# A change to a kernel

A Trainium2 kernel in raw Bass. Each change is traced through the code before it is run; then its result is given, and at the end why.

## The inputs

From the reference program:

~~~python
kernel_name = 'mk_cond_resid_d4_seqx_r4_b38c88'
~~~

The reference program's inputs, by name, type and shape:

~~~text
x: float32 [128, 64, 256]
cond_1024: float32 [128, 256]
itok_BxS_2_50255: int32 [128, 64]
L0_cond_W_z: float32 [256, 256]
L0_cond_U_z: float32 [256, 256]
L0_cond_C_z: float32 [256, 256]
L0_cond_b_z: float32 [256]
L0_cond_W_r: float32 [256, 256]
L0_cond_U_r: float32 [256, 256]
L0_cond_C_r: float32 [256, 256]
L0_cond_b_r: float32 [256]
L0_cond_W: float32 [256, 256]
L0_cond_U: float32 [256, 256]
L0_cond_C: float32 [256, 256]
L0_cond_b: float32 [256]
L1_cond_time_maa_k: float32 [256]
L1_cond_time_maa_r: float32 [256]
L1_cond_w_recept: float32 [256, 256]
L1_cond_w_key: float32 [16, 256, 512]
L1_cond_w_value: float32 [16, 512, 256]
L2_cond_W: float32 [256, 512]
L2_cond_b: float32 [256]
L2_cond_alpha: float32 [256]
L3_cond_Wx: float32 [256, 256]
L3_cond_Wh: float32 [256, 256]
L3_cond_b: float32 [256]
~~~

## The kernel

This version passes the check below. Parts that the changes do not touch are left out, as marked.

~~~python
import numpy as np
from contextlib import ExitStack
import concourse.bass as bass
import concourse.mybir as mybir
F32 = mybir.dt.float32
F32R = mybir.dt.float32r
I32 = mybir.dt.int32
ALU = mybir.AluOpType
ACT = mybir.ActivationFunctionType
AX = mybir.AxisListType
P = 128
B, T, D = 128, 64, 256
K = D // P
W = K * B
NP = T // 2
E, F = 16, 512
C = B * T // E
FT = F // P
ST = C // P
NSLOT = E * C
HASH = 5099 % E
NVEC = 8
V_BZ, V_BR, V_BH, V_MK, V_MR, V_B2, V_AL, V_B3 = range(NVEC)
C_R, C_Z, C_H = range(3)
U_R, U_Z, U_H, L2_H, L3_H = range(5)
S_R, S_Z, S_H, S_REC, S_L2, S_L3 = range(6)
HI, LO = 0, 1
AHEAD = 4
EARLY = 2
def wait_past(eng, sem, count):
    if not isinstance(count, int) or count > 0:
        eng.wait_ge(sem, count)
def exists(m, end=NP, start=0):
    return not isinstance(m, int) or start <= m < end
def build(nc, x, cond, ids, cmats, mats, smats, vecs, w_key, w_value, out, rows, yrows):
    with ExitStack() as ctx:
        scope = [ctx]
        def sb(name, shape, dt=F32):
            return scope[0].enter_context(nc.sbuf_tensor(name, shape, dt))
        def sem(name):
            return ctx.enter_context(nc.semaphore(name))
        bank = [ctx.enter_context(nc.psum_tensor(f"bank{i}", [P, 512], F32)) for i in range(8)]
        def pair_of(bk):
            return bk[:, :].rearrange("p (o s b) -> p o s b", o=K, s=2)
        xs = sb("xs", [P, (T + 1) * W])
# ... lines 46 to 52 stand in the diff
        idx = sb("idx", [P, 4], I32)
        wkv = sb("wkv", [P, 2, 2, K * F])
        ein = sb("ein", [P, 2, ST, D])
        rr = sb("rr", [P, 2, 2 * W])
        dx2 = sb("dx2", [P, 2 * W])
        xr = sb("xr", [P, 2 * W])
        xrs = sb("xrs", [P, 2, 2, K, B], F32R)
        with ExitStack() as phase:
# ... lines 61 to 66 stand in the diff
            count = sb("count", [P, E * T])
            total, before = sb("total", [P, E]), sb("before", [P, E])
            lower = sb("lower", [P, P])
            id_i = sb("id_i", [P, T], I32)
            ef, pos, keep, slot_f = (sb(n, [P, T]) for n in ("ef", "pos", "keep", "slot_f"))
        scope[0] = ctx
        wkr = sb("wkr", [P, 2, 2, K, F], F32R)
        wvr = sb("wvr", [P, 2, 2, FT, D], F32R)
        with ExitStack() as phase:
            scope[0] = phase
            wsrc = sb("wsrc", [P, 6, K, D])
            v2 = sb("v2", [P, 3, K, 2, B])
            xsp = sb("xsp", [P, 2, 2, 2, K, B], F32R)
            h = sb("h", [P, 2, W])
            rg = sb("rg", [P, K, B])
            zg = sb("zg", [P, K, B])
            hh = sb("hh", [P, K, B])
# ... lines 84 to 91 stand in the diff
            hrel = sb("hrel", [P, 2, C])
            hsq = sb("hsq", [P, C])
            hidr = sb("hidr", [P, 2, FT, C], F32R)
            yo = sb("yo", [P, 2, ST, D])
        with ExitStack() as phase:
            scope[0] = phase
            yrow = sb("yrow", [P, 4, D])
            x2s = sb("x2s", [P, 2, 2, K, B], F32R)
            x3s = sb("x3s", [P, 2, 2, K, B], F32R)
            h2 = sb("h2", [P, 2, W])
# ... lines 102 to 111 stand in the diff
        ws_hi, ws_lo = sem("ws_hi"), sem("ws_lo")
        x_hi, x_lo = sem("x_hi"), sem("x_lo")
        h_ready = sem("h_ready")
        proj_mm = [sem(f"proj_mm_{g}") for g in "rzh"]
        cond_in = [sem(f"cond_in_{g}") for g in "rzh"]
        r_mm, z_mm, c_mm = sem("r_mm"), sem("z_mm"), sem("c_mm")
        r_sig, z_sig, c_tanh = sem("r_sig"), sem("z_sig"), sem("c_tanh")
# ... lines 119 to 125 stand in the diff
        einT_mm, ein_hi, ein_lo = sem("einT_mm"), sem("ein_hi"), sem("ein_lo")
        h_mm, rel_ready, sq_ready = sem("h_mm"), sem("rel_ready"), sem("sq_ready")
        hid_hi, hid_lo = sem("hid_hi"), sem("hid_lo")
        o_mm, o_ready = sem("o_mm"), sem("o_ready")
        y_out = [sem("y_out0"), sem("y_out1")]
        idy_ready = sem("idy_ready")
        gath = [sem(f"gath{i}") for i in range(4)]
        dx2_ready, xr_ready, xr_hi, xr_lo = sem("dx2_ready"), sem("xr_ready"), sem("xr_hi"), sem("xr_lo")
        rec_mm, rec_sig, yT_mm, ry_ready = sem("rec_mm"), sem("rec_sig"), sem("yT_mm"), sem("ry_ready")
        x2_ready, x2_hi, x2_lo = sem("x2_ready"), sem("x2_hi"), sem("x2_lo")
        x3_ready, x3_hi, x3_lo = sem("x3_ready"), sem("x3_hi"), sem("x3_lo")
        x2_used, x3_used = sem("x2_used"), sem("x3_used")
        h2_ready, h3_ready, hl_ready = sem("h2_ready"), sem("h3_ready"), sem("hl_ready")
        g_mm, g_sig, gz_ready, pre_ready = sem("g_mm"), sem("g_sig"), sem("gz_ready"), sem("pre_ready")
# ... lines 140 to 145 stand in the diff
            return bass.ds(t * W + W, W)
        def pair(n, before=0):
            return bass.ds(n * 2 * W + (1 - before) * W, 2 * W)
        def half(k):
            return slice(k * B, (k + 1) * B)
        def split_of(tile):
            return lambda c, k: tile[:, c, :, k, :]
        block = ctx.enter_context(nc.Block())
        @block.sync
# ... lines 155 to 173 stand in the diff
            def load_kv(e, u):
                sp.dma_start(wkv[:, u, 0, :], w_key[:, bass.ds(e * K * F, K * F)]).then_inc(kv_in[u], 16)
                sp.dma_start(wkv[:, u, 1, :], w_value[:, bass.ds(e * FT * D, FT * D)]).then_inc(kv_in[u], 16)
            def load_rows(e, u):
                sp.dma_start(ein[:, u, :, :],
                             rows[bass.ds(e * C, C), :].rearrange("(s p) d -> p s d", p=P)).then_inc(ein_in[u], 16)
            def store(e, u):
                sp.wait_ge(o_ready, (e + 1) * 2)
                sp.dma_start(yrows[bass.ds(e * C, C), :].rearrange("(s p) d -> p s d", p=P),
# ... lines 183 to 190 stand in the diff
                for u in range(2):
                    sp.wait_ge(w_lo, (2 * n + u - 1) * 2)
                    load_kv(2 * n + u, u)
                    sp.wait_ge(einT_mm, (2 * n + u - 1) * K)
# ... lines 195 to 198 left out
            with sp.Fori(0, NP) as n:
                sp.wait_ge(out_ready, n + 1)
                sp.dma_start(out[:, bass.ds(n * 2 * W, 2 * W)], xs[:, pair(n)]).then_inc(stored, 16)
            sp.wait_ge(stored, 16 * NP)
        @block.tensor
        def _(pe):
            gates = [bank[0:2], bank[2:4], bank[4:6]]
            MISC, TR = bank[6], bank[7]
            def prod32(dst, w, rhs, start):
                for o in range(K):
                    for k in range(K):
# ... lines 210 to 215 stand in the diff
                    mm = pe.matmul(pair_of(bk)[:, o, :, :], wr[:, m, a, k, o * P:(o + 1) * P], rhs(b, k),
                                   start=(o, k, a, b) == (0, 0, HI, HI), stop=False, skip_group_check=True)
                return mm
# ... lines 219 to 226 stand in the diff
                    pe.wait_ge(total_ready, 1)
                    pe.matmul(MISC[:, 0:E], lower[:, :], total[:, :], start=True, stop=True).then_inc(before_mm, 1)
            def turn_rows(t):
                pe.wait_ge(xk_ready, t + 1)
# ... lines 231 to 234 left out
            def pair_a(n, q):
                xn = split_of(xsp[:, 1 - q, :, :, :, :])
                for s in range(2):
                    t = 2 * n + s
                    pe.wait_ge(h_ready, t + 1)
                    more = exists(n + 1)
                    for g, (m, done) in enumerate(((U_R, r_mm), (U_Z, z_mm), (U_H, c_mm))):
                        if s == 0:
                            pe.wait_ge(cond_in[g], n + 1)
                        if g == 2:
                            if more and s == 0:
                                pe.wait_ge(x_lo, n + 2)
                                prod_split(gates[0][1 - q], S_R, xn, 0, 4)
                            if more and s == 1:
                                prod_split(gates[1][1 - q], S_Z, xn, 6, 10)
                            pe.wait_ge(rh_ready, t + 1)
                        rhs = (lambda k: rg[:, k, :]) if g == 2 else (lambda k: h[:, s, half(k)])
                        prod32(step_of(gates[g][q], s), wm[:, m, :, :], rhs, False).then_inc(done, 1)
                    if more and s == 0:
                        prod_split(gates[0][1 - q], S_R, xn, 4).then_inc(proj_mm[0], 1)
                        prod_split(gates[1][1 - q], S_Z, xn, 0, 6)
# ... lines 256 to 261 stand in the diff
            for g, m in enumerate((S_R, S_Z, S_H)):
                pe.wait_ge(ws_lo, g + 1)
                prod_split(gates[g][0], m, split_of(xsp[:, 0, :, :, :, :])).then_inc(proj_mm[g], 1)
            pe.wait_ge(um_in, 16)
            pe.wait_ge(v_ready, 3)
            pair_a(0, 0)
            pair_a(1, 1)
            with pe.Fori(1, NP // 2 - 1) as i:
                pair_a(2 * i, 0)
                pair_a(2 * i + 1, 1)
# ... lines 272 to 282 stand in the diff
                wait_past(pe, ein_lo, e * K)
                for k in range(K):
# ... lines 285 to 287 left out
            def hidden(e, u):
                pe.wait_ge(ein_lo, (e + 1) * K)
                pe.wait_ge(w_lo, e * 2 + 1)
# ... lines 291 to 309 left out
            def experts(i, last=False):
                for u in range(2):
                    hidden(2 * i + u, u)
# ... lines 313 to 327 stand in the diff
                    pe.wait_ge(gath[2 * q + s], count * 16)
                    for k in range(K):
                        mm = pe.transpose(Y[q][:, s * W + k * B:s * W + (k + 1) * B],
                                          yrow[:, 2 * q + s, k * P:(k + 1) * P], ident[:, :])
                mm.then_inc(yT_mm, 1)
            def proj2(n, q):
                pe.wait_ge(x2_lo, n + 1)
                prod_split(G[q], S_L2, split_of(x2s)).then_inc(x2_used, 1)
# ... lines 336 to 344 left out
            def pair_c(n, q, i):
# ... lines 346 to 352 left out
                    step3(2 * n - 3, q, 1)
                if exists(n):
# ... lines 355 to 365 stand in the diff
                pair_c(2 * i, 0, i)
                pair_c(2 * i + 1, 1, i)
            for n in range(NP - AHEAD, NP + 2):
                pair_c(n, n % 2, n // 2)
        @block.scalar
        def _(act):
# ... lines 372 to 387 stand in the diff
            def row_out(t, u, sent):
# ... lines 389 to 395 stand in the diff
                                                            (zg, ACT.Sigmoid, z_mm, z_sig),
                                                            (hh, ACT.Tanh, c_mm, c_tanh))):
                        act.wait_ge(mm, t + 1)
                        act.activation(dst[:, :, :], pair_of(gates[g][q])[:, :, s, :], f).then_inc(done, 1)
# ... lines 400 to 443 stand in the diff
                    act.wait_ge(einT_mm, e * K + k + 1)
                    if k == 0:
                        wait_past(act, h_mm, e * FT)
                    act.activation(einr[:, HI, k, :], TT[k][:, :], ACT.Copy).then_inc(ein_hi, 1)
            def expert(e, u, sent, last=False):
# ... lines 449 to 456 left out
                for j in range(2):
                    act.activation(yo[:, u, 2 * j:2 * j + 2, :].rearrange("p s d -> p (s d)"),
                                   OB[2 * u + j][:, :], ACT.Copy).then_inc(o_ready, 1)
# ... lines 460 to 462 left out
            with act.Fori(1, E // 2 - 1) as i:
                expert(2 * i, 0, i)
# ... lines 465 to 471 stand in the diff
                wait_past(act, x2_used, n)
                act.activation(flat(x2s, HI), xs[:, pair(n)], ACT.Copy).then_inc(x2_hi, 1)
            def high_x3(n):
# ... lines 475 to 477 left out
                act.activation(flat(x3s, HI), xs[:, pair(n)], ACT.Copy).then_inc(x3_hi, 1)
            def gate2(t, q, s):
                act.wait_ge(g_mm, t + 1)
                for k in range(K):
                    a = act.activation(g2[:, half(k)], pair_of(G[q])[:, k, s, :], ACT.Sigmoid,
                                       bias=vec[:, V_B2, k:k + 1])
# ... lines 484 to 487 left out
            def state3(t, q, s, n):
                act.wait_ge(p3_mm, t + 1)
                wait_past(act, out_ready, n - 1)
                for k in range(K):
                    a = act.activation(h3[:, 2 * q + s, half(k)], pair_of(Q[q])[:, k, s, :], ACT.Tanh,
                                       bias=vec[:, V_B3, k:k + 1])
                a.then_inc(h3_ready, 1)
            def pair_c(n, q):
# ... lines 496 to 498 left out
                    gate2(2 * n, q, 0)
                if exists(n - 2):
# ... lines 501 to 507 stand in the diff
                if exists(n):
                    gate2(2 * n + 1, q, 1)
                if exists(n + 2):
                    high_x2(n + 2)
# ... lines 512 to 518 stand in the diff
                pair_c(2 * i, 0)
                pair_c(2 * i + 1, 1)
            for n in range(NP - AHEAD, NP + 2):
                pair_c(n, n % 2)
        @block.vector
        def _(dve):
            gates = [bank[0:2], bank[2:4], bank[4:6]]
            MISC = bank[6]
            dve.memset(zeros[:, :], 0.0).then_inc(zeros_set, 1)
            dve.memset(h[:, 0, :], 0.0).then_inc(h_ready, 1)
            chain = [0]
            def link(ins):
                chain[0] += 1
                ins.then_inc(route_step, 1)
                dve.wait_ge(route_step, chain[0])
            def route():
# ... lines 535 to 540 left out
                link(dve.tensor_tensor(onehot[:, :, :], eidx[:, :, :],
                                       ef[:, :].unsqueeze(1).broadcast_to([P, E, T]), ALU.is_equal))
                dve.wait_ge(consts, 2)
                link(dve.tensor_tensor_scan(count[:, :], carry[:, :], onehot[:, :, :].rearrange("p e t -> p (e t)"),
                                            0.0, ALU.mult, ALU.add))
# ... lines 546 to 563 stand in the diff
                dve.wait_ge(ws_hi, m + 1)
                low(wr[:, m, LO, :, :], wsrc[:, m, :, :], wr[:, m, HI, :, :], ws_lo)
            def low_x(n, q):
                dve.wait_ge(x_hi, n + 1)
# ... lines 568 to 587 stand in the diff
                                  ALU.add).then_inc(cond_in[g], 1)
            for g in range(3):
                add_cond(g, 0, 0)
            low_x(1, 1)
            def mix(t, u):
                dve.wait_ge(dx_ready, t + 1)
                wait_past(dve, tr_mm, t)
                for k in range(K):
# ... lines 596 to 619 stand in the diff
                    dve.tensor_tensor(hn, c, wh[:, :], ALU.subtract).then_inc(h_ready, 1)
                    if exists(n + 1):
                        if s == 0:
                            add_cond(0, n + 1, 1 - q)
                        else:
                            add_cond(1, n + 1, 1 - q)
# ... lines 626 to 667 stand in the diff
                    dve.wait_ge(ein_hi, e * K + k + 1)
                    low(einr[:, LO, k, :], TT[k][:, :], einr[:, HI, k, :], ein_lo)
# ... lines 670 to 687 left out
            expert(E - 1, last=True)
            Y = bank[6:8]
            dve.wait_ge(y_out[0], 16 * (E // 2))
# ... lines 691 to 696 stand in the diff
                dve.tensor_tensor(rr[:, q, :], Y[q][:, :], rr[:, q, :], ALU.mult).then_inc(ry_ready, 1)
            def low_x2(n):
                dve.wait_ge(x2_hi, n + 1)
                low(flat(x2s, LO), xs[:, pair(n)], flat(x2s, HI), x2_lo)
# ... lines 701 to 706 left out
            def inner(t):
# ... lines 708 to 711 left out
                dve.tensor_tensor(pre[:, :], gz[:, :], hl[:, :], ALU.add).then_inc(pre_ready, 1)
            def add_h2(t, s):
                dve.wait_ge(h2_ready, t + 2)
                dve.tensor_tensor(xs[:, at(t)], xs[:, at(t)], h2[:, s, :], ALU.add).then_inc(x3_ready, 1)
            def pair_c(n, q):
                if exists(n - 1):
                    low_x3(n - 1)
                if exists(n):
# ... lines 720 to 731 stand in the diff
                if exists(n + 2):
                    low_x2(n + 2)
# ... lines 734 to 745 left out
        def _(pool):
# ... lines 747 to 762 left out
            def step_a(t, u):
                own_wait()
                pool.wait_ge(h_ready, t + 2)
                pool.tensor_tensor(xs[:, at(t)], xs[:, at(t)], h[:, 1 - u, :], ALU.add).then_inc(x1_ready, 1)
                own_wait()
                pool.wait_ge(x1_ready, t + 1)
                wait_past(pool, xk_ready, t - 1)
                pool.tensor_tensor(dx[:, u, :], xs[:, at(t - 1)], xs[:, at(t)], ALU.subtract).then_inc(dx_ready, 1)
            def scatter(t, u, sent):
                wait_past(pool, scat[u], sent * 16)
                pool.tensor_copy(idx[:, u:u + 1], slot_i[:, bass.ds(t, 1)]).then_inc(idx_ready, 1)
                pool.wait_ge(idx_ready, t + 1)
                pool.wait_ge(row_ready, t + 1)
# ... lines 776 to 802 stand in the diff
                wait_past(pool, o_mm, e - 1)
                for j, wide in enumerate((wkr, wvr)):
                    part = [wide[:, u, c, :, :].rearrange("p a b -> p (a b)") for c in (HI, LO)]
                    pool.sem_inc(pool_paced, 1)
                    pool.tensor_copy(part[HI], wkv[:, u, j, :]).then_inc(w_hi, 1)
                    pool.wait_ge(w_hi, e * 2 + j + 1)
                    pool.tensor_tensor(part[LO], wkv[:, u, j, :], part[HI].bitcast(F32), ALU.subtract).then_inc(w_lo, 1)
            pool.wait_ge(w_lo, 2)
# ... lines 811 to 823 left out
            def add_y(n, q):
                pool.wait_ge(ry_ready, n + 1)
                if exists(n + 1):
                    pool.wait_ge(dx2_ready, n + 2)
                pool.sem_inc(pool_paced, 1)
                pool.tensor_tensor(xs[:, pair(n)], xs[:, pair(n)], rr[:, q, :], ALU.add).then_inc(x2_ready, 1)
            def add_h3(n, q):
                own_wait()
                pool.wait_ge(h3_ready, 2 * n + 3)
                pool.tensor_tensor(xs[:, pair(n)], xs[:, pair(n)],
# ... lines 834 to 842 stand in the diff
                        gather(n + 4, q, s, i + 2)
                if exists(n - 2):
                    add_h3(n - 2, q)
            pool.wait_ge(y_out[0], 16 * (E // 2))
            pool.wait_ge(y_out[1], 16 * (E // 2))
# ... lines 848 to 856 left out
def kernel(x, cond_1024, itok_BxS_2_50255, L0_cond_W_z, L0_cond_U_z, L0_cond_C_z, L0_cond_b_z, L0_cond_W_r,
# ... lines 858 to 864 left out
    cmats = [L0_cond_C_r, L0_cond_C_z, L0_cond_C]
# ... lines 866 to 890 left out
~~~

## The check

Each version is built for the chip and then run in the instruction-level simulator with its race detector on. The run must end, and the outputs must be finite and agree with the reference within bounds. A version can fail by a data race, a semaphore race, a deadlock, NaN or inf, wrong values, a read of memory that it has not written, or a refusal by the build. The simulator fills memory that was never written with NaN and refuses most reads of bytes that still belong to an earlier tile.

## Change 1, to the kernel above

~~~diff
--- before.py
+++ after.py
@@ -46,7 +46,6 @@
         wm = sb("wm", [P, 5, K, D])
         wr = sb("wr", [P, 6, 2, K, D], F32R)
         vec = sb("vec", [P, NVEC, K])
-        leak = sb("leak", [P, K])
         leak_t = sb("leak_t", [P, W])
         ident = sb("ident", [P, P])
         slot_i = sb("slot_i", [P, T], I32)
@@ -61,6 +60,7 @@
             scope[0] = phase
             wc = sb("wc", [P, 3, K, D])
             zeros = sb("zeros", [P, D])
+            warm = sb("warm", [P, 1])
             onehot = sb("onehot", [P, E, T])
             eidx = sb("eidx", [P, E, T])
             carry = sb("carry", [P, E * T])
@@ -84,8 +84,7 @@
             wh = sb("wh", [P, W])
             dx = sb("dx", [P, 2, W])
             xk = sb("xk", [P, W])
-            row = sb("row", [P, 2, D])
-            warm = sb("warm", [P, 1])
+            row = sb("row", [P, 4, D])
         with ExitStack() as phase:
             scope[0] = phase
             einr = sb("einr", [P, 2, K, C], F32R)
@@ -102,10 +101,12 @@
             h3 = sb("h3", [P, 4, W])
             g2 = sb("g2", [P, W])
             gz, pre, hl = sb("gz", [P, W]), sb("pre", [P, W]), sb("hl", [P, W])
-        x_in, c_in, id_in = sem("x_in"), sem("c_in"), sem("id_in")
-        cm_in, um_in, ws_in, wrest_in = sem("cm_in"), sem("um_in"), sem("ws_in"), sem("wrest_in")
+        x0_in, x_in, c_in, id_in = sem("x0_in"), sem("x_in"), sem("c_in"), sem("id_in")
+        cm_in = [sem(f"cm_in_{g}") for g in "rzh"]
+        um_in, ws_in, wrest_in = sem("um_in"), sem("ws_in"), sem("wrest_in")
         zfill, zeros_set = sem("zfill"), sem("zeros_set")
         consts, const_step, warmed = sem("consts"), sem("const_step"), sem("warmed")
+        leak_ready = sem("leak_ready")
         route_step = sem("route_step")
         total_ready, before_mm, slots_ready = sem("total_ready"), sem("before_mm"), sem("slots_ready")
         v_mm, v_ready = sem("v_mm"), sem("v_ready")
@@ -119,7 +120,7 @@
         rh_ready, wh_ready, ph_ready = sem("rh_ready"), sem("wh_ready"), sem("ph_ready")
         x1_ready, dx_ready, xk_ready = sem("x1_ready"), sem("dx_ready"), sem("xk_ready")
         tr_mm, row_ready, idx_ready = sem("tr_mm"), sem("row_ready"), sem("idx_ready")
-        scat = [sem("scat0"), sem("scat1")]
+        scat = [sem(f"scat{i}") for i in range(4)]
         kv_in = [sem("kv_in0"), sem("kv_in1")]
         ein_in = [sem("ein_in0"), sem("ein_in1")]
         w_hi, w_lo = sem("w_hi"), sem("w_lo")
@@ -140,6 +141,11 @@
         p3_mm, out_ready, stored = sem("p3_mm"), sem("out_ready"), sem("stored")
         pool_paced = sem("pool_paced")
         FIRST = 4
+        row_slots = range(4)
+        def loads_of(n):
+            if isinstance(n, int) and n < FIRST:
+                return 16
+            return (n - (FIRST - 2)) * 16
         ZPARTS = 4
         ZR = NSLOT // ZPARTS
         def at(t):
@@ -155,19 +161,17 @@
         def _(sp):
             sp.dma_start(xs[:, 0:W], cond).then_inc(c_in, 16)
             sp.dma_start(vec[:, :, :], vecs).then_inc(c_in, 16)
-            sp.dma_start(xs[:, pair(0)], x[:, 0:2 * W]).then_inc(x_in, 16)
+            sp.dma_start(xs[:, pair(0)], x[:, 0:2 * W]).then_inc(x0_in, 16)
             sp.dma_start(wsrc[:, 0:3, :, :], smats[:, 0:3, :, :]).then_inc(ws_in, 16)
             sp.dma_start(wm[:, U_R:U_H + 1, :, :], mats[:, U_R:U_H + 1, :, :]).then_inc(um_in, 16)
-            for n in range(1, FIRST):
-                sp.wait_ge(x_in, n * 16)
-                sp.dma_start(xs[:, pair(n)], x[:, n * 2 * W:(n + 1) * 2 * W]).then_inc(x_in, 16)
+            sp.dma_start(xs[:, W + 2 * W:W + FIRST * 2 * W], x[:, 2 * W:FIRST * 2 * W]).then_inc(x_in, 16)
             sp.wait_ge(zeros_set, 1)
             for i in range(ZPARTS):
                 sp.dma_start(rows[i * ZR:(i + 1) * ZR, :].rearrange("(p s) d -> p s d", p=P),
                              zeros[:, :].unsqueeze(1).broadcast_to([P, ZR // P, D])).then_inc(zfill, 16)
             sp.dma_start(yrows[NSLOT:NSLOT + 1, :], zeros[0:1, :]).then_inc(zfill, 16)
             with sp.Fori(FIRST, NP) as n:
-                sp.wait_ge(x_in, n * 16)
+                sp.wait_ge(x_in, loads_of(n) - 16)
                 sp.dma_start(xs[:, pair(n)], x[:, bass.ds(n * 2 * W, 2 * W)]).then_inc(x_in, 16)
             sp.dma_start(wsrc[:, 3:6, :, :], smats[:, 3:6, :, :]).then_inc(wrest_in, 16)
             sp.dma_start(wm[:, L2_H:L3_H + 1, :, :], mats[:, L2_H:L3_H + 1, :, :]).then_inc(wrest_in, 16)
@@ -183,8 +187,8 @@
                              yo[:, u, :, :]).then_inc(y_out[u], 16)
             load_kv(0, 0)
             load_kv(1, 1)
-            sp.wait_ge(scat[0], 16 * NP)
-            sp.wait_ge(scat[1], 16 * NP)
+            for u in row_slots:
+                sp.wait_ge(scat[u], 16 * (T // 4))
             load_rows(0, 0)
             load_rows(1, 1)
             with sp.Fori(1, E // 2) as n:
@@ -210,6 +214,10 @@
                         mm = pe.matmul(dst(o), w[:, k, o * P:(o + 1) * P], rhs(k),
                                        start=start and o == 0 and k == 0, stop=k == K - 1, skip_group_check=True)
                 return mm
+            def receptance(n, bk):
+                pe.wait_ge(xr_lo, n + 1)
+                wait_past(pe, rec_sig, n)
+                prod_split(bk, S_REC, split_of(xrs)).then_inc(rec_mm, 1)
             def prod_split(bk, m, rhs, first=0, last=6 * K):
                 passes = [(o, k, a, b) for o in range(K) for k in range(K) for a, b in ((HI, HI), (HI, LO), (LO, HI))]
                 for o, k, a, b in passes[first:last]:
@@ -219,8 +227,8 @@
             def step_of(bk, s):
                 return lambda o: pair_of(bk)[:, o, s, :]
             pe.wait_ge(c_in, 32)
-            pe.wait_ge(cm_in, 16)
             for g, m in enumerate((C_R, C_Z, C_H)):
+                pe.wait_ge(cm_in[m], 16)
                 prod32(lambda o: gates[g][1][:, half(o)], wc[:, m, :, :], lambda k: xs[:, half(k)], True).then_inc(v_mm, 1)
                 if g == 0:
                     pe.wait_ge(consts, 4)
@@ -256,6 +264,8 @@
                     if more and s == 1:
                         prod_split(gates[1][1 - q], S_Z, xn, 10).then_inc(proj_mm[1], 1)
                         prod_split(gates[2][1 - q], S_H, xn).then_inc(proj_mm[2], 1)
+                    if isinstance(t, int) and t == T - 2:
+                        receptance(0, MISC)
                     if exists(t - 1, end=T):
                         turn_rows(t - 1)
             pe.wait_ge(x_lo, 1)
@@ -272,11 +282,6 @@
             pair_a(NP - 2, 0)
             pair_a(NP - 1, 1)
             turn_rows(T - 1)
-            REC = bank[4]
-            def receptance(n):
-                pe.wait_ge(xr_lo, n + 1)
-                wait_past(pe, rec_sig, n)
-                prod_split(REC, S_REC, split_of(xrs)).then_inc(rec_mm, 1)
             TT, HB, OB = bank[0:2], bank[2:4], bank[4:8]
             def turn_in(e, u, n):
                 pe.wait_ge(ein_in[u], (n + 1) * 16)
@@ -313,15 +318,14 @@
                     if not (last and u):
                         turn_in(2 * i + u + 1, 1 - u, i + u)
                     project(2 * i + u, u)
-            for n in range(EARLY):
-                receptance(n)
+            receptance(1, MISC)
             turn_in(0, 0, 0)
             pe.wait_ge(rec_sig, EARLY)
             experts(0)
             with pe.Fori(1, E // 2 - 1) as i:
                 experts(i)
             experts(E // 2 - 1, last=True)
-            G, Q, Y = bank[0:2], bank[2:4], bank[6:8]
+            G, Q, REC, Y = bank[0:2], bank[2:4], bank[4], bank[6:8]
             def turn_y(n, q, count):
                 wait_past(pe, ry_ready, n - 1)
                 for s in range(2):
@@ -355,11 +359,12 @@
                     step2(2 * n + 1, q, 1)
                 if exists(n - 1):
                     proj3(n - 1, 1 - q)
-                if exists(n + 3, start=EARLY):
-                    receptance(n + 3)
+                if exists(n + 3, start=EARLY + 1):
+                    receptance(n + 3, REC)
                 if exists(n - 1):
                     step3(2 * n - 2, 1 - q, 0)
             pe.wait_ge(o_ready, E * 2)
+            receptance(EARLY, REC)
             for n in range(-AHEAD, 4):
                 pair_c(n, n % 2, n // 2)
             with pe.Fori(2, NP // 2 - 2) as i:
@@ -372,16 +377,20 @@
             def own_wait():
                 act.wait_ge(zeros_set, 1)
             act.dma_start(id_i[:, :], ids).then_inc(id_in, 16)
-            act.dma_start(wc[:, :, :, :], cmats).then_inc(cm_in, 16)
+            for m in (C_R, C_Z, C_H):
+                act.dma_start(wc[:, m, :, :], cmats[:, m, :, :]).then_inc(cm_in[m], 16)
             act.wait_ge(zeros_set, 1)
             act.activation(warm[:, :], zeros[:, 0:1], ACT.Sigmoid).then_inc(warmed, 1)
             gates = [bank[0:2], bank[2:4], bank[4:6]]
-            TR = bank[7]
+            MISC, TR = bank[6], bank[7]
             def split_matrix(m):
                 act.activation(wr[:, m, HI, :, :], wsrc[:, m, :, :], ACT.Copy).then_inc(ws_hi, 1)
             def split_x(n, q):
                 own_wait()
-                act.wait_ge(x_in, (n + 1) * 16)
+                if isinstance(n, int) and n == 0:
+                    act.wait_ge(x0_in, 16)
+                else:
+                    act.wait_ge(x_in, loads_of(n))
                 wait_past(act, proj_mm[2], n - 1)
                 act.activation(xsp[:, q, HI, :, :, :].rearrange("p s k b -> p (s k b)"),
                                xs[:, pair(n)], ACT.Copy).then_inc(x_hi, 1)
@@ -389,7 +398,37 @@
                 act.wait_ge(tr_mm, t + 1)
                 wait_past(act, scat[u], sent * 16)
                 act.activation(row[:, u, :], TR[:, 0:D], ACT.Copy).then_inc(row_ready, 1)
-            def pair_a(n, q):
+            def split_first(j):
+                if j == 0:
+                    act.wait_ge(slots_ready, 1)
+                    act.wait_ge(zfill, 16 * (ZPARTS + 1))
+                    act.wait_ge(kv_in[0], 32)
+                act.activation((wkr, wvr)[j][:, 0, HI, :, :].rearrange("p a b -> p (a b)"), wkv[:, 0, j, :], ACT.Copy)\
+                   .then_inc(w_hi, 1)
+            def high_xr(n):
+                act.wait_ge(xr_ready, n + 1)
+                wait_past(act, rec_mm, n)
+                act.activation(xrs[:, HI, :, :, :].rearrange("p s k b -> p (s k b)"), xr[:, :], ACT.Copy)\
+                   .then_inc(xr_hi, 1)
+            def receptance(n, q, bk):
+                act.wait_ge(rec_mm, n + 1)
+                act.activation(rr[:, q, :].rearrange("p (s k b) -> p k s b", s=2, k=K), pair_of(bk), ACT.Sigmoid)\
+                   .then_inc(rec_sig, 1)
+            def spare(t):
+                if t == T - 8:
+                    act.wait_ge(wrest_in, 32)
+                if T - 8 <= t < T - 5:
+                    split_matrix(3 + t - (T - 8))
+                if t == T - 5:
+                    split_first(0)
+                if t == T - 4:
+                    high_xr(0)
+                if t == T - 3:
+                    split_first(1)
+                if t == T - 1:
+                    receptance(0, 0, MISC)
+                    high_xr(1)
+            def pair_a(n, q, i):
                 for s in range(2):
                     t = 2 * n + s
                     for g, (dst, f, mm, done) in enumerate(((rg, ACT.Sigmoid, r_mm, r_sig),
@@ -400,44 +439,32 @@
                         if g == 1 and s == 0 and exists(n + 2):
                             split_x(n + 2, q)
                     if exists(t - 1, end=T):
-                        row_out(t - 1, 1 - s, n - 1 + s)
+                        row_out(t - 1, (2 * q + s - 1) % 4, i - 1 if q == s == 0 else i)
+                    if isinstance(t, int):
+                        spare(t)
             split_x(0, 0)
             act.wait_ge(ws_in, 16)
             for m in range(3):
                 split_matrix(m)
+            act.wait_ge(c_in, 32)
+            for g, v in enumerate((V_BR, V_BZ, V_BH)):
+                act.wait_ge(v_mm, g + 1)
+                for k in range(K):
+                    a = act.activation(v2[:, g, k, :, :],
+                                       gates[g][1][:, half(k)].unsqueeze(1).broadcast_to([P, 2, B]),
+                                       ACT.Identity, bias=vec[:, v, k:k + 1])
+                a.then_inc(v_ready, 1)
             split_x(1, 1)
-            pair_a(0, 0)
-            pair_a(1, 1)
-            with act.Fori(1, NP // 2 - 1) as i:
-                pair_a(2 * i, 0)
-                pair_a(2 * i + 1, 1)
-            act.wait_ge(wrest_in, 32)
-            split_matrix(3)
-            pair_a(NP - 2, 0)
-            split_matrix(4)
-            split_matrix(5)
-            pair_a(NP - 1, 1)
-            row_out(T - 1, 1, NP - 1)
-            REC = bank[4]
-            act.wait_ge(slots_ready, 1)
-            act.wait_ge(v_ready, 3)
-            act.wait_ge(zfill, 16 * (ZPARTS + 1))
-            act.wait_ge(kv_in[0], 32)
-            for j, wide in enumerate((wkr, wvr)):
-                act.activation(wide[:, 0, HI, :, :].rearrange("p a b -> p (a b)"), wkv[:, 0, j, :], ACT.Copy)\
-                   .then_inc(w_hi, 1)
-            def flat(t, c):
-                return t[:, c, :, :, :].rearrange("p s k b -> p (s k b)")
-            def high_xr(n):
-                act.wait_ge(xr_ready, n + 1)
-                act.activation(flat(xrs, HI), xr[:, :], ACT.Copy).then_inc(xr_hi, 1)
-            def receptance(n, q):
-                act.wait_ge(rec_mm, n + 1)
-                act.activation(rr[:, q, :].rearrange("p (s k b) -> p k s b", s=2, k=K), pair_of(REC), ACT.Sigmoid)\
-                   .then_inc(rec_sig, 1)
-            for n in range(EARLY):
-                high_xr(n)
-                receptance(n, n % 2)
+            for n in range(4):
+                pair_a(n, n % 2, n // 2)
+            with act.Fori(2, NP // 2 - 2) as i:
+                pair_a(2 * i, 0, i)
+                pair_a(2 * i + 1, 1, i)
+            for n in range(NP - 4, NP):
+                pair_a(n, n % 2, n // 2)
+            row_out(T - 1, 3, T // 4 - 1)
+            receptance(1, 1, MISC)
+            high_xr(2)
             TT, HB, OB = bank[0:2], bank[2:4], bank[4:8]
             def split_in(e):
                 for k in range(K):
@@ -465,7 +492,9 @@
                 expert(2 * i + 1, 1, i)
             expert(E - 2, 0, E // 2 - 1)
             expert(E - 1, 1, E // 2 - 1, last=True)
-            G, Q = bank[0:2], bank[2:4]
+            G, Q, REC = bank[0:2], bank[2:4], bank[4]
+            def flat(t, c):
+                return t[:, c, :, :, :].rearrange("p s k b -> p (s k b)")
             def high_x2(n):
                 own_wait()
                 act.wait_ge(x2_ready, n + 1)
@@ -501,7 +530,7 @@
                     state3(2 * n - 4, q, 0, n - 2)
                 if exists(n):
                     state2(2 * n, 0)
-                if exists(n + 3, start=EARLY):
+                if exists(n + 3, start=AHEAD - 1):
                     high_xr(n + 3)
                 if exists(n - 2):
                     state3(2 * n - 3, q, 1, n - 2)
@@ -512,7 +541,7 @@
                 if exists(n):
                     state2(2 * n + 1, 1)
                 if exists(n + 3, start=EARLY):
-                    receptance(n + 3, 1 - q)
+                    receptance(n + 3, 1 - q, REC)
             for n in range(-AHEAD, 4):
                 pair_c(n, n % 2)
             with act.Fori(2, NP // 2 - 2) as i:
@@ -546,18 +575,24 @@
                 count3 = count[:, :].rearrange("p (e t) -> p e t", t=T)
                 dve.tensor_copy(total[:, :], count3[:, :, T - 1:T].rearrange("p e t -> p (e t)"))\
                    .then_inc(total_ready, 1)
-            def place():
+            def place(part):
                 count3 = count[:, :].rearrange("p (e t) -> p e t", t=T)
-                dve.wait_ge(before_mm, 1)
-                link(dve.tensor_copy(before[:, :], MISC[:, 0:E]))
-                link(dve.tensor_tensor(count3, count3, before[:, :].unsqueeze(2).broadcast_to([P, E, T]), ALU.add))
-                link(dve.tensor_tensor(count3, count3, onehot[:, :, :], ALU.mult))
-                link(dve.tensor_reduce(pos[:, :], count3.rearrange("p e t -> p t e"), AX.X, ALU.add))
-                link(dve.tensor_single_scalar(keep[:, :], pos[:, :], float(C), ALU.is_le))
-                link(dve.tensor_scalar(slot_f[:, :], ef[:, :], float(C), float(-1 - NSLOT), ALU.mult, ALU.add))
-                link(dve.tensor_tensor(slot_f[:, :], slot_f[:, :], pos[:, :], ALU.add))
-                link(dve.tensor_tensor(slot_f[:, :], slot_f[:, :], keep[:, :], ALU.mult))
-                dve.tensor_scalar(slot_i[:, :], slot_f[:, :], float(NSLOT), None, ALU.add).then_inc(slots_ready, 1)
+                if part == 0:
+                    dve.wait_ge(before_mm, 1)
+                    link(dve.tensor_copy(before[:, :], MISC[:, 0:E]))
+                    link(dve.tensor_tensor(count3, count3, before[:, :].unsqueeze(2).broadcast_to([P, E, T]),
+                                           ALU.add))
+                if part == 1:
+                    link(dve.tensor_tensor(count3, count3, onehot[:, :, :], ALU.mult))
+                if part == 2:
+                    link(dve.tensor_reduce(pos[:, :], count3.rearrange("p e t -> p t e"), AX.X, ALU.add))
+                if part == 3:
+                    link(dve.tensor_single_scalar(keep[:, :], pos[:, :], float(C), ALU.is_le))
+                    link(dve.tensor_scalar(slot_f[:, :], ef[:, :], float(C), float(-1 - NSLOT), ALU.mult, ALU.add))
+                    link(dve.tensor_tensor(slot_f[:, :], slot_f[:, :], pos[:, :], ALU.add))
+                    link(dve.tensor_tensor(slot_f[:, :], slot_f[:, :], keep[:, :], ALU.mult))
+                    dve.tensor_scalar(slot_i[:, :], slot_f[:, :], float(NSLOT), None, ALU.add)\
+                       .then_inc(slots_ready, 1)
             def low(dst, src, high, done):
                 dve.tensor_tensor(dst, src, high.bitcast(F32), ALU.subtract).then_inc(done, 1)
             def low_matrix(m):
@@ -568,20 +603,13 @@
                 f = [xsp[:, q, c, :, :, :].rearrange("p s k b -> p (s k b)") for c in (HI, LO)]
                 low(f[LO], xs[:, pair(n)], f[HI], x_lo)
             route()
-            place()
             low_x(0, 0)
+            place(0)
             for m in range(3):
                 low_matrix(m)
-            dve.wait_ge(c_in, 32)
-            for g, v in enumerate((V_BR, V_BZ, V_BH)):
-                dve.wait_ge(v_mm, g + 1)
-                for k in range(K):
-                    a = dve.tensor_scalar(v2[:, g, k, :, :],
-                                          gates[g][1][:, half(k)].unsqueeze(1).broadcast_to([P, 2, B]),
-                                          vec[:, v, k:k + 1], None, ALU.add)
-                a.then_inc(v_ready, 1)
-            dve.wait_ge(v_ready, 3)
             def add_cond(g, n, q):
+                if isinstance(n, int) and n == 0:
+                    dve.wait_ge(v_ready, g + 1)
                 dve.wait_ge(proj_mm[g], n + 1)
                 bk = gates[g][q]
                 dve.tensor_tensor(bk[:, :], bk[:, :], v2[:, g, :, :, :].rearrange("p k s b -> p (k s b)"),
@@ -596,24 +624,55 @@
                     a = dve.scalar_tensor_tensor(xk[:, half(k)], dx[:, u, half(k)], vec[:, V_MK, k:k + 1],
                                                  xs[:, bass.ds(t * W + W + k * B, B)], ALU.mult, ALU.add)
                 a.then_inc(xk_ready, 1)
+            def low_first(j):
+                part = [(wkr, wvr)[j][:, 0, c, :, :].rearrange("p a b -> p (a b)") for c in (HI, LO)]
+                dve.wait_ge(w_hi, j + 1)
+                low(part[LO], wkv[:, 0, j, :], part[HI], w_lo)
+            def mix_r(n):
+                dve.wait_ge(dx2_ready, n + 1)
+                wait_past(dve, xr_lo, n)
+                xr3, dx3 = (v[:, :].rearrange("p (s k b) -> p s k b", s=2, k=K) for v in (xr, dx2))
+                x3 = xs[:, pair(n)].rearrange("p (s k b) -> p s k b", s=2, k=K)
+                for k in range(K):
+                    a = dve.scalar_tensor_tensor(xr3[:, :, k, :], dx3[:, :, k, :], vec[:, V_MR, k:k + 1],
+                                                 x3[:, :, k, :], ALU.mult, ALU.add)
+                a.then_inc(xr_ready, 1)
+            def low_xr(n):
+                dve.wait_ge(xr_hi, n + 1)
+                f = [xrs[:, c, :, :, :].rearrange("p s k b -> p (s k b)") for c in (HI, LO)]
+                low(f[LO], xr[:, :], f[HI], xr_lo)
+            def spare(t):
+                if t < 3:
+                    place(t + 1)
+                if t == 4:
+                    dve.tensor_scalar(leak_t[:, :].rearrange("p (k b) -> p k b", k=K),
+                                      vec[:, V_AL, :].unsqueeze(2).broadcast_to([P, K, B]), -1.0, 1.0,
+                                      ALU.mult, ALU.add).then_inc(leak_ready, 1)
+                if T - 8 <= t < T - 5:
+                    low_matrix(3 + t - (T - 8))
+                if t == T - 5:
+                    mix_r(0)
+                if t == T - 4:
+                    low_first(0)
+                if t == T - 3:
+                    low_xr(0)
+                if t == T - 2:
+                    mix_r(1)
+                    low_first(1)
             def pair_a(n, q):
                 for s in range(2):
                     t = 2 * n + s
                     hp, hn = h[:, s, :], h[:, 1 - s, :]
+                    r, z, c = (g[:, :, :].rearrange("p k b -> p (k b)") for g in (rg, zg, hh))
                     dve.wait_ge(h_ready, t + 1)
                     dve.wait_ge(r_sig, t + 1)
-                    r = rg[:, :, :].rearrange("p k b -> p (k b)")
-                    dve.tensor_tensor(r, r, hp, ALU.mult)\
-                       .then_inc(rh_ready, 1)
-                    z = zg[:, :, :].rearrange("p k b -> p (k b)")
+                    dve.tensor_tensor(r, r, hp, ALU.mult).then_inc(rh_ready, 1)
                     dve.wait_ge(z_sig, t + 1)
                     dve.scalar_tensor_tensor(wh[:, :], z, 1.0, hp, ALU.subtract, ALU.mult).then_inc(wh_ready, 1)
                     if exists(t - 1, end=T):
                         mix(t - 1, 1 - s)
                     dve.wait_ge(c_tanh, t + 1)
-                    c = hh[:, :, :].rearrange("p k b -> p (k b)")
-                    dve.tensor_tensor(c, z, c, ALU.mult)\
-                       .then_inc(ph_ready, 1)
+                    dve.tensor_tensor(c, z, c, ALU.mult).then_inc(ph_ready, 1)
                     dve.wait_ge(wh_ready, t + 1)
                     dve.wait_ge(ph_ready, t + 1)
                     wait_past(dve, x1_ready, t)
@@ -626,42 +685,26 @@
                             add_cond(2, n + 1, 1 - q)
                     if s == 0 and exists(n + 2):
                         low_x(n + 2, q)
-            pair_a(0, 0)
-            link(dve.tensor_scalar(leak[:, :], vec[:, V_AL, :], -1.0, 1.0, ALU.mult, ALU.add))
-            dve.tensor_copy(leak_t[:, :].rearrange("p (k b) -> p k b", k=K),
-                            leak[:, :].unsqueeze(2).broadcast_to([P, K, B])).then_inc(v_ready, 1)
-            pair_a(1, 1)
-            with dve.Fori(1, NP // 2 - 1) as i:
+                    if isinstance(t, int):
+                        spare(t)
+            for n in range(4):
+                pair_a(n, n % 2)
+            with dve.Fori(2, NP // 2 - 2) as i:
                 pair_a(2 * i, 0)
                 pair_a(2 * i + 1, 1)
-            low_matrix(3)
-            pair_a(NP - 2, 0)
-            low_matrix(4)
-            low_matrix(5)
-            pair_a(NP - 1, 1)
-            mix(T - 1, 1)
-            for j, wide in enumerate((wkr, wvr)):
-                part = [wide[:, 0, c, :, :].rearrange("p a b -> p (a b)") for c in (HI, LO)]
-                dve.wait_ge(w_hi, j + 1)
-                low(part[LO], wkv[:, 0, j, :], part[HI], w_lo)
-            def flat(t, c):
-                return t[:, c, :, :, :].rearrange("p s k b -> p (s k b)")
-            def mix_r(n):
-                wait_past(dve, xr_lo, n)
-                dve.wait_ge(dx2_ready, n + 1)
-                xr3, dx3 = (v[:, :].rearrange("p (s k b) -> p s k b", s=2, k=K) for v in (xr, dx2))
-                x3 = xs[:, pair(n)].rearrange("p (s k b) -> p s k b", s=2, k=K)
-                for k in range(K):
-                    a = dve.scalar_tensor_tensor(xr3[:, :, k, :], dx3[:, :, k, :], vec[:, V_MR, k:k + 1],
-                                                 x3[:, :, k, :], ALU.mult, ALU.add)
-                a.then_inc(xr_ready, 1)
-            def low_xr(n):
-                dve.wait_ge(xr_hi, n + 1)
-                low(flat(xrs, LO), xr[:, :], flat(xrs, HI), xr_lo)
-            mix_r(0)
-            for n in range(EARLY):
-                low_xr(n)
-                mix_r(n + 1)
+            for n in range(NP - 4, NP):
+                pair_a(n, n % 2)
+            t = T - 1
+            dve.wait_ge(h_ready, t + 2)
+            dve.tensor_tensor(xs[:, at(t)], xs[:, at(t)], h[:, 0, :], ALU.add).then_inc(x1_ready, 1)
+            dve.wait_ge(x1_ready, t + 1)
+            dve.wait_ge(xk_ready, t - 1)
+            dve.tensor_tensor(dx[:, 1, :], xs[:, at(t - 1)], xs[:, at(t)], ALU.subtract).then_inc(dx_ready, 1)
+            mix(t, 1)
+            low_xr(1)
+            mix_r(2)
+            low_xr(2)
+            mix_r(3)
             TT = bank[0:2]
             def low_in(e):
                 for k in range(K):
@@ -691,6 +734,8 @@
             dve.wait_ge(y_out[1], 16 * (E // 2))
             dve.tensor_copy(h2[:, 1, :], xs[:, 0:W]).then_inc(h2_ready, 1)
             dve.tensor_copy(h3[:, 3, :], xs[:, 0:W]).then_inc(h3_ready, 1)
+            def flat(t, c):
+                return t[:, c, :, :, :].rearrange("p s k b -> p (s k b)")
             def gate_y(n, q):
                 dve.wait_ge(yT_mm, n + 1)
                 dve.wait_ge(rec_sig, n + 1)
@@ -720,12 +765,15 @@
                     inner(2 * n)
                 if exists(n + 2):
                     gate_y(n + 2, q)
+                if isinstance(n, int) and n + 2 == 0:
+                    dve.wait_ge(ry_ready, 1)
+                    dve.tensor_tensor(xs[:, pair(0)], xs[:, pair(0)], rr[:, 0, :], ALU.add).then_inc(x2_ready, 1)
                 if exists(n):
                     add_h2(2 * n, 0)
                     decay(2 * n + 1, 1)
-                if exists(n + 3, start=EARLY):
+                if exists(n + 3, start=AHEAD - 1):
                     low_xr(n + 3)
-                if exists(n + 4, start=EARLY + 1):
+                if exists(n + 4, start=AHEAD):
                     mix_r(n + 4)
                 if exists(n):
                     inner(2 * n + 1)
@@ -776,27 +824,34 @@
                 pool.sem_inc(pool_paced, 1)
                 pool.indirect_dma_start(rows, bass.IndirectOffsetOnAxis(idx[:, u:u + 1], axis=0), row[:, u, :], None,
                                         bounds_check=last_slot, oob_is_err=False).then_inc(scat[u], 16)
-            step_a(0, 0)
-            step_a(1, 1)
-            pool.wait_ge(slots_ready, 1)
-            pool.wait_ge(zfill, 16 * (ZPARTS + 1))
-            scatter(0, 0, 0)
-            step_a(2, 0)
-            scatter(1, 1, 0)
-            step_a(3, 1)
-            scatter(2, 0, 1)
-            with pool.Fori(2, NP) as n:
-                step_a(2 * n, 0)
-                scatter(2 * n - 1, 1, n - 1)
-                step_a(2 * n + 1, 1)
-                scatter(2 * n, 0, n)
-            scatter(T - 1, 1, NP - 1)
             def deltas(n):
                 wait_past(pool, xr_ready, n)
                 own_wait()
                 pool.tensor_tensor(dx2[:, :], xs[:, pair(n, before=1)], xs[:, pair(n)], ALU.subtract)\
                     .then_inc(dx2_ready, 1)
-            for n in range(EARLY + 1):
+            def pair_a(n, q, i):
+                for s in range(2):
+                    t = 2 * n + s
+                    if exists(t, end=T - 1):
+                        step_a(t, s)
+                    if isinstance(t, int) and t == 1:
+                        pool.wait_ge(slots_ready, 1)
+                        pool.wait_ge(zfill, 16 * (ZPARTS + 1))
+                    if exists(t - 1, end=T):
+                        scatter(t - 1, (2 * q + s - 1) % 4, i - 1 if q == s == 0 else i)
+                    if isinstance(t, int) and t == T - 8:
+                        deltas(0)
+                    if isinstance(t, int) and t == T - 3:
+                        deltas(1)
+            for n in range(4):
+                pair_a(n, n % 2, n // 2)
+            with pool.Fori(2, NP // 2 - 2) as i:
+                pair_a(2 * i, 0, i)
+                pair_a(2 * i + 1, 1, i)
+            for n in range(NP - 4, NP):
+                pair_a(n, n % 2, n // 2)
+            scatter(T - 1, 3, T // 4 - 1)
+            for n in range(EARLY, AHEAD):
                 deltas(n)
             def split_weights(e, u, n):
                 pool.wait_ge(kv_in[u], (n + 1) * 32)
@@ -834,9 +889,9 @@
                                    h3[:, 2 * q:2 * q + 2, :].rearrange("p s w -> p (s w)"), ALU.add)\
                     .then_inc(out_ready, 1)
             def pair_c(n, q, i):
-                if exists(n + 4, start=EARLY + 1):
+                if exists(n + 4, start=AHEAD):
                     deltas(n + 4)
-                if exists(n + 2):
+                if exists(n + 2, start=1):
                     add_y(n + 2, q)
                 if exists(n + 4):
                     for s in range(2):
~~~

### Trace

1. The diff in order.
 - Buffers: `leak` goes; `warm` moves to the first phase; `row` grows to 4 slots.
 - Semaphores: `x0_in`, three `cm_in`, `leak_ready`, four `scat`. `loads_of` is new.
 - SP: one DMA loads pairs 1 to 3; the waits on `x_in` and `scat` are renumbered.
 - PE: `receptance` moves; calls 0 and 1 use MISC (bank 6), call 2 runs after the experts on bank 4.
 - ACT: writes `v2`; `spare(t)` holds matrix splits, the first expert split, `high_xr` and receptance; `row_out` uses 4 slots.
 - DVE: `place` is cut in four; `spare` holds `leak_t`, the low halves and `mix_r`; step_a(63) and the first y addition move here.
 - Pool: loop peeled, `deltas` 0 and 1 early, `add_y` starts at 1.

2. Space. Permanent part: xs 66560, wm 10240, wr 24576, vec 64, leak_t 1024, ident 512, slot_i 256, idx 16, wkv 16384, ein 8192, rr 4096, dx2 2048, xr 2048, xrs 4096: 140112. With wkr and wvr (16384 each): 172880. Second phase: wsrc 12288, v2 6144, xsp 8192, h 2048, rg/zg/hh 3072, wh 1024, dx 2048, xk 1024, row 4096: 39936. The total is 212816. The Trainium skill puts the usable part of a partition at about 208 KiB, 224 less 16, which is 212992. Little remains; rounding idx up to 32 still fits.

3. x loads. `x_in` is 16 after the block of pairs 1 to 3. SP at n=4 waits 16 and raises to 32; ACT asks `loads_of(4)` = 32. At n=31 it asks 464 = 16 + 28*16. Slices `3W:9W` and `2W:8W` are both 6W wide. Pair 0 has its own semaphore.

4. Start-up. PE waits `cm_in[m]` per matrix, each filled by its own DMA. DVE lost `wait_ge(c_in, 32)`; is `vec` read too early? ACT waits c_in 32 before writing `v2`, and `add_cond(g, 0, 0)` waits `v_ready` g+1 before `mix` or `leak_t` read vec. ACT reads banks 1, 3, 5 after `v_mm`, while the n=0 projections write 0, 2, 4; PE waits `v_ready` 3 before pair_a. The ACTIVATE bias is a legal [P,1] pointer and its PSUM source is legal.
 Cycle? DVE route gives total_ready, PE gives before_mm, place(0) ends, low_matrix gives ws_lo, PE projects. Of PE, ACT waits here only for v_mm, which PE issues before ws_lo. No cycle.

5. `slots_ready` now comes at DVE t=2. Pool blocks on it after step_a(1). DVE t=2 needs x1_ready 2 and dx_ready 2, both from step_a(1), and tr_mm 1. ACT rows 0 to 3 need no scatter; row 4 waits `scat[0]` 16. The chain moves.

6. Row slots. Row t-1 = 4i+2q+s-1. At i=0, q=1, s=0: row 1, slot 1, sent 0. At i=2, q=s=0: row 7, slot 3, sent 1, which is 7//4. The last, row 63, takes slot 3 with sent 15. SP waits 16*16 on each. idx has four columns, so no index column is shared.

7. First-phase memory under wkr and wvr. Offsets: wc 0 to 6144, zeros to 7168, warm, onehot, eidx, carry, count to about 23556, then total, before, lower. ACT writes wkr HI (0 to 4096) at t=59, after slots_ready, zfill 80 and kv_in 32, and after it consumed v_mm 3. DVE writes wkr LO (4096 to 8192) at t=60, over zeros and warm. Is the warm write ordered? ACT issues it first on the queue the skill calls strict FIFO, and DVE waits `w_hi` 1 from a later ACT instruction. wvr LO covers lower, whose PE reader raised before_mm, awaited in place(0). SP's reads of zeros are behind zfill.

8. Early receptance. Pool deltas(0) at t=56; DVE mix_r(0) at 59; ACT high_xr(0) at 60; DVE low_xr(0) at 61; PE receptance(0) at 62; ACT sigmoid at 63. wr[3] is low-split at 56, before xr_lo. deltas(1) at 61 waits xr_ready 1; mix_r(1) at 62 waits dx2_ready 2 and xr_lo 1. high_xr(1) waits rec_mm 1, so xrs is free. `start` falls only on the first pass, and bank 6 has no other open group. receptance(1) waits rec_sig 1, and PE waits rec_sig 2 before bank 6 serves OB.

9. The tail. DVE takes step_a(63). Could its x1_ready or dx_ready increment mix with Pool's? pair_a at t=63 has already waited x1_ready 63, and mix(62) dx_ready 63, so all Pool increments are in. h[:,0] is the final state; xk_ready 62 frees dx[:,1]. Pool scatter(63), then deltas(2) (xr_ready 2) and deltas(3) (xr_ready 3, mix_r(2)). mix_r(2) waits dx2_ready 3 and xr_lo 2; ACT high_xr(2) waits xr_ready 3 and rec_mm 2; then low_xr(2), mix_r(3). Nothing circular.

10. The last phase. receptance(2, bank 4) follows o_ready 2E. ACT handles it at n=-1, filling rr[0]; high_x2(0) at n=-2 had waited x2_ready 1, so rr[0] was consumed. At n=0: high_xr(3), low_xr(3), PE receptance(3), deltas(4) (xr_ready 4), mix_r(4): counts agree.
 x2_ready has two producers. Could Pool's add_y(1) satisfy the wait for 1 ahead of DVE? add_y(1) waits ry_ready 2, raised by gate_y(1), which follows DVE's addition on its in-order queue. The addition waits ry_ready 1, and deltas 0 and 1 were awaited through dx2_ready.

11. Phase overlap: einr lies on wsrc, whose last reader low_matrix(5) precedes xr_lo 2 and thus einT. yo lies on part of row; SP waits all scat before loading rows, and yo comes after that.

12. v_ready now ends at 3, and no printed line waits on `leak_ready`. The readers of `leak_t` are in left-out lines; the printed waits on v_ready ask for at most 3. The write at t=4 is far ahead of any decay.

13. No printed line yields a fault. The riskiest new access is DVE's wkr LO write over zeros, warm and wc while the recurrence still runs, closed by `dve.wait_ge(w_hi, j + 1)` behind ACT's waits on slots_ready and zfill. The space margin and the unseen leak_t wait leave some doubt. The forecast is a pass.

Verdict before the run: it passes the check (chance of passing: 80 in 100).

### Result

The version passed the check.

## Why change 1 passed

A near version failed with a semaphore race:

~~~text
SemaphoreRace: Activation (I-2066) waits for semaphore $100 x_in >= 16, which can be met by SP (I-54) (incremented it to 16) and also by SP (I-57) (incremented it to 32): on hardware the wait may pass after either.
~~~

From that version to this one:

~~~diff
--- before.py
+++ after.py
@@ -102,5 +102,5 @@
             g2 = sb("g2", [P, W])
             gz, pre, hl = sb("gz", [P, W]), sb("pre", [P, W]), sb("hl", [P, W])
-        x_in, c_in, id_in = sem("x_in"), sem("c_in"), sem("id_in")
+        x0_in, x_in, c_in, id_in = sem("x0_in"), sem("x_in"), sem("c_in"), sem("id_in")
         cm_in = [sem(f"cm_in_{g}") for g in "rzh"]
         um_in, ws_in, wrest_in = sem("um_in"), sem("ws_in"), sem("wrest_in")
@@ -145,6 +145,6 @@
         def loads_of(n):
             if isinstance(n, int) and n < FIRST:
-                return 16 if n == 0 else 32
-            return (n - (FIRST - 3)) * 16
+                return 16
+            return (n - (FIRST - 2)) * 16
         ZPARTS = 4
         ZR = NSLOT // ZPARTS
@@ -162,5 +162,5 @@
             sp.dma_start(xs[:, 0:W], cond).then_inc(c_in, 16)
             sp.dma_start(vec[:, :, :], vecs).then_inc(c_in, 16)
-            sp.dma_start(xs[:, pair(0)], x[:, 0:2 * W]).then_inc(x_in, 16)
+            sp.dma_start(xs[:, pair(0)], x[:, 0:2 * W]).then_inc(x0_in, 16)
             sp.dma_start(wsrc[:, 0:3, :, :], smats[:, 0:3, :, :]).then_inc(ws_in, 16)
             sp.dma_start(wm[:, U_R:U_H + 1, :, :], mats[:, U_R:U_H + 1, :, :]).then_inc(um_in, 16)
@@ -388,5 +388,8 @@
             def split_x(n, q):
                 own_wait()
-                act.wait_ge(x_in, loads_of(n))
+                if isinstance(n, int) and n == 0:
+                    act.wait_ge(x0_in, 16)
+                else:
+                    act.wait_ge(x_in, loads_of(n))
                 wait_past(act, proj_mm[2], n - 1)
                 act.activation(xsp[:, q, HI, :, :, :].rearrange("p s k b -> p (s k b)"),
~~~

The pass depends most on the changed x loads. Pair 0 and the block of pairs 1 to 3 are two DMAs from SP with no wait between them.

The message from the near version gives the rule: a wait that counts one increment but can also be met by another is a semaphore race when that other is ordered neither after the wait nor after the counted one. There both loads raised `x_in`, and `return 16 if n == 0 else 32` made ACT wait for 16 before splitting pair 0. SP (I-54) or SP (I-57) could meet that wait. They are the pair 0 load and the block load: these are the first two increments of `x_in` in SP's code, and the two DMAs between them fit the numbers 54 and 57. The DMA skill page agrees: completions of two DMAs in flight on one semaphore can mix, so 16 does not prove that the first has landed.

Here the load of `xs[:, pair(0)]` raises `x0_in`, which has one producer, and ACT uses `act.wait_ge(x0_in, 16)`. The block alone takes `x_in` to 16. Each later load is issued only after `sp.wait_ge(x_in, loads_of(n) - 16)`: 16 before pair 4, whose reader waits for 32, and 448 before pair 31, whose reader waits for 464. One load of `x_in` is therefore in flight at a time.

On a chip. No chip run of this version is shown, and a pass in the simulator leaves that open.

The trace in hindsight. The forecast was right. Step 3 holds the deciding fact, "Pair 0 has its own semaphore", with correct counts: 16, 32 and 464 = 16 + 28*16. It does not say what sharing would do, and step 13 names the `wkr` LO write as the riskiest place instead. The space sum in step 2 recounts to 212816 bytes, and the build accepted it. Step 10 closes another semaphore with two producers, `x2_ready`, through `ry_ready` 2, as step 9 does for `x1_ready` and `dx_ready`. Step 12 rests on left-out readers of `leak_t`; the pass settles that doubt for the checker but does not show which line waits.

To carry over. When a change removes the wait between two DMA loads, check that they do not raise one semaphore that a reader tests for the first load alone, unless the second load's increment is still ordered after that wait or after the first load's increment. If the check fails, give the separately awaited load its own semaphore and recount every later threshold on the old one.
